# A change to a kernel

A Trainium2 kernel in Tile. Each change is traced through the code before it is run; then its result is given, and at the end why.

## The inputs

From the reference program:

~~~python
kernel_name = 'mk_gnn_resnorm_d4_gnn_r8_89de73'
~~~

The reference program's inputs, by name, type and shape:

~~~text
x: float32 [12500, 64]
src: int32 [200000]
dst: int32 [200000]
edge_type_33: int32 [200000]
edge_weight1: float32 [200000, 1]
L0_gnn_relation_emb: float32 [32, 64]
L1_gnn_msg_W: float32 [2, 64, 129]
L1_gnn_msg_b: float32 [2, 64]
L1_gnn_gru_Wih: float32 [2, 192, 64]
L1_gnn_gru_bih: float32 [2, 192]
L1_gnn_gru_Whh: float32 [2, 192, 64]
L1_gnn_gru_bhh: float32 [2, 192]
L2_gnn_W1_l: float32 [64, 16]
L2_gnn_b1: float32 [16]
L2_gnn_W1_r: float32 [64, 16]
L2_gnn_W2_l: float32 [16, 64]
L2_gnn_b2: float32 [64]
L2_gnn_W2_r: float32 [16, 64]
L3_gnn_W1_l: float32 [128, 64]
L3_gnn_b1: float32 [128]
L3_gnn_W1_r: float32 [128, 64]
L3_gnn_W2_l: float32 [64, 128]
L3_gnn_b2: float32 [64]
L3_gnn_W2_r: float32 [64, 128]
~~~

## The kernel

This version passes the check below. Parts that the changes do not touch are left out, as marked.

~~~python
from contextlib import ExitStack
import numpy as np
import concourse.bass as bass
import concourse.tile as tile
from concourse import mybir
from concourse.bass import ds
from concourse.masks import make_identity
from concourse._compat import with_exitstack
F32 = mybir.dt.float32
BF16 = mybir.dt.bfloat16
I32 = mybir.dt.int32
I16 = mybir.dt.int16
# ... lines 13 to 19 left out
P = 128
N = 12500
E = 200000
D = 64
NB = (N + P - 1) // P
# ... lines 25 to 28 left out
G = 7
# ... lines 30 to 43 left out
GN = 2 * P
NG = NB // 2
# ... lines 46 to 51 left out
HG = 7
# ... lines 53 to 62 left out
def general(ctx: ExitStack, tc: tile.TileContext, ins, out: bass.AP):
    nc = tc.nc
    vec, act, pool, pe = nc.vector, nc.scalar, nc.gpsimd, nc.tensor
    tt, ts, stt, copy = vec.tensor_tensor, vec.tensor_scalar, vec.scalar_tensor_tensor, vec.tensor_copy
    const = ctx.enter_context(tc.tile_pool(name="const", bufs=1))
    dram = ctx.enter_context(tc.tile_pool(name="dram", bufs=1, space=DRAM))
# ... lines 69 to 94 left out
    nc.sync.dma_start(out=t2_b, in_=ins["t2_b"].to_broadcast([P, D]))
# ... lines 96 to 99 left out
    with ExitStack() as st:
# ... lines 101 to 105 left out
        before = sp.tile([P, P], F32, name="before")
# ... lines 107 to 125 left out
        for key, other, meta, w, blk in (("src", "dst", meta_s, 4, blk_s), ("dst", "src", meta_d, 2, blk_d)):
# ... lines 127 to 160 left out
            tt(ge, tile_no.unsqueeze(2).to_broadcast([VP, VJ, NB]),
               end[:VP].unsqueeze(1).to_broadcast([VP, VJ, NB]), OP.is_ge)
# ... lines 163 to 167 left out
            slot = sp.tile([EP, EJ], F32, name="slot")
# ... lines 169 to 182 left out
            with tc.For_i(0, EJ, SCAT) as j:
# ... lines 184 to 188 left out
                for c in range(SCAT):
# ... lines 190 to 194 left out
                    done.append(s)
    keep = ctx.enter_context(tc.tile_pool(name="keep", bufs=1))
# ... lines 197 to 222 left out
    def gather(o, table, ix):
        pool.indirect_dma_start(out=o, out_offset=None, in_=table[:, :],
                                in_offset=bass.IndirectOffsetOnAxis(ap=ix, axis=0))
    def one_hot(o, col, width):
        n = col.shape[1]
        tt(o, iota_n[:, :width].unsqueeze(1).to_broadcast([P, n, width]),
           col.unsqueeze(2).to_broadcast([P, n, width]), OP.is_equal)
# ... lines 230 to 237 left out
    def add_to_blocks(ps, bt, v0, w):
        vals = blocks_of(bt, v0, DVE)
        for k in range(G):
            s = acc[:, ds(vals[k] * w, w)]
            i = tt(s, s, ps[:, k * w : (k + 1) * w], OP.add)
        used[DVE].append(i)
    def sum_rows(table, w, meta, mw, blk):
        vec.memset(acc[:, : NB * w], 0.0)
        with ExitStack() as st:
            wp = st.enter_context(tc.tile_pool(name="sum_w", bufs=4))
            pp = st.enter_context(tc.tile_pool(name="sum_p", bufs=4, space=PSUM))
            with tc.For_i(0, NT, TI) as i:
                used.clear()
                mt, bt, ix = load_tiles(wp, meta, mw, blk, i)
                for v0 in range(0, TI, G):
                    gt = wp.tile([P, G, w], F32, name="gt")
                    for k in range(G):
                        gather(gt[:, k, :], table, ix[:, v0 + k : v0 + k + 1])
                    oh = wp.tile([P, G, P], F32, name="oh")
                    one_hot(oh, mt[:, v0 : v0 + G, 1], P)
                    ps = pp.tile([P, G * w], F32, name="ps")
                    for k in range(G):
                        pe.matmul(ps[:, k * w : (k + 1) * w], oh[:, k, :], gt[:, k, :], start=True, stop=True)
                    add_to_blocks(ps, bt, v0, w)
    def layer_norm(cp, o, y):
# ... lines 263 to 266 left out
        tt(y, y, s.unsqueeze(2).to_broadcast([P, n, D]), OP.subtract)
# ... lines 268 to 273 left out
        tt(o, y, v.unsqueeze(2).to_broadcast([P, n, D]), OP.mult)
# ... lines 275 to 310 left out
    def edge_coefficients(cp, T, HS, RS, dots):
# ... lines 312 to 314 left out
        def both(a):
            return a.unsqueeze(1).to_broadcast([P, 2, SB])
# ... lines 317 to 464 left out
    def hyper_hop(table):
        w = D + 2
        vec.memset(acc, 0.0)
        with ExitStack() as st:
            wp = st.enter_context(tc.tile_pool(name="hop_w", bufs=2))
            cp = st.enter_context(tc.tile_pool(name="hop_c", bufs=1))
            pp = st.enter_context(tc.tile_pool(name="hop_p", bufs=1, space=PSUM))
            with tc.For_i(0, NT, TI) as i:
                used.clear()
                mt, bt, ix = load_tiles(wp, meta_s, 4, blk_s, i)
                for s0 in range(0, TI, SB):
                    T = wp.tile([P, SB, D + 2], F32, name="T")
                    HS = wp.tile([P, SB, HW], F32, name="HS")
                    RS = wp.tile([P, SB, D + 2], F32, name="RS")
# ... lines 479 to 481 left out
                    for g0 in range(0, SB, G):
                        v0, gs = s0 + g0, slice(g0, g0 + G)
                        for k in range(G):
                            gather(T[:, g0 + k, :], table, ix[:, v0 + k : v0 + k + 1])
# ... lines 486 to 505 left out
                        used[PE].append(m)
# ... lines 507 to 513 left out
                    for g0 in range(0, SB, G):
                        v0, gs = s0 + g0, slice(g0, g0 + G)
                        def wide(c):
                            return c[:, gs].unsqueeze(2).to_broadcast([P, G, D])
# ... lines 518 to 529 left out
                        ps = pp.tile([P, G * w], F32, name="ps", bufs=2)
                        for k in range(G):
                            pe.matmul(ps[:, k * w : (k + 1) * w], oh[:, g0 + k, :], msg[:, k, :],
                                      start=True, stop=True)
                        add_to_blocks(ps, bt, v0, w)
    for hop in range(2):
        hyper_hop(hyper_nodes())
        av = acc_of(D + 2)
        with tc.tile_pool(name="c1", bufs=2) as cp:
# ... lines 539 to 541 left out
            for c, cs in chunks():
                e = H[:, cs, 0:D]
                tt(e, av[:, cs, 0:D], d[:, cs].unsqueeze(2).to_broadcast([P, CH, D]), OP.mult)
# ... lines 545 to 551 left out
                tt(e, e, s.unsqueeze(2).to_broadcast([P, CH, D]), OP.mult)
# ... lines 553 to 563 left out
    for r in range(2):
# ... lines 565 to 569 left out
        with ExitStack() as st:
            wp = st.enter_context(tc.tile_pool(name="gru_w", bufs=2))
            pp = st.enter_context(tc.tile_pool(name="gru_p", bufs=1, space=PSUM))
            for b0, n in groups():
# ... lines 574 to 576 left out
                tt(u[:, :n, D:], cur[:, bs, 0:D], cur[:, bs, D + 1 : D + 2].to_broadcast([P, n, D]), OP.mult)
# ... lines 578 to 589 left out
                at = wp.tile([D + 1, GB, P], F32, name="at")
# ... lines 591 to 613 left out
    with ExitStack() as l2:
# ... lines 615 to 618 left out
        with ExitStack() as st:
            wp = st.enter_context(tc.tile_pool(name="s1_w", bufs=2))
            pp = st.enter_context(tc.tile_pool(name="s1_p", bufs=2, space=PSUM))
# ... lines 622 to 627 left out
                py = pp.tile([P, GB, 32], F32, name="py")
# ... lines 629 to 639 left out
        tt(h16, av[:, :, 0:16], dinv.unsqueeze(2).to_broadcast([P, NB, 16]), OP.mult)
# ... lines 641 to 646 left out
        tt(hc[:, :, 0:16], acc_of(16), dinv.unsqueeze(2).to_broadcast([P, NB, 16]), OP.mult)
        with ExitStack() as st:
            wp = st.enter_context(tc.tile_pool(name="s2_w", bufs=2))
            pp = st.enter_context(tc.tile_pool(name="s2_p", bufs=2, space=PSUM))
# ... lines 651 to 656 left out
                py = pp.tile([P, GB, D], F32, name="py")
# ... lines 658 to 667 left out
    with ExitStack() as st:
        wp = st.enter_context(tc.tile_pool(name="t_w", bufs=2))
        pp = st.enter_context(tc.tile_pool(name="t_p", bufs=2, space=PSUM))
        for b0, n in groups():
            bs = slice(b0, b0 + n)
            m = wp.tile([P, GB, D], F32, name="m")
            tt(m[:, :n, :], av[:, bs, :], dinv[:, bs].unsqueeze(2).to_broadcast([P, n, D]), OP.mult)
# ... lines 675 to 694 left out
            tt(H[:, bs, 0:D], pq[:, :n, D:], t2_b.unsqueeze(1).to_broadcast([P, n, D]), OP.add)
    sum_rows(table, D, meta_d, 2, blk_d)
    with tc.tile_pool(name="c3", bufs=2) as cp:
        for c, cs in chunks():
            t = cp.tile([P, CH, D], F32, name="t")
            tt(t, av[:, cs, :], dinv[:, cs].unsqueeze(2).to_broadcast([P, CH, D]), OP.mult)
# ... lines 701 to 717 left out
def fast(ctx: ExitStack, tc: tile.TileContext, ins, out: bass.AP, flag):
    nc = tc.nc
    vec, act, pool, pe = nc.vector, nc.scalar, nc.gpsimd, nc.tensor
    tt, ts, stt, copy = vec.tensor_tensor, vec.tensor_scalar, vec.scalar_tensor_tensor, vec.tensor_copy
    const = ctx.enter_context(tc.tile_pool(name="const", bufs=1))
    dram = ctx.enter_context(tc.tile_pool(name="dram", bufs=1, space=DRAM))
# ... lines 724 to 734 left out
    slc = const.tile([P, NG, NG], F16, name="slc")
# ... lines 736 to 738 left out
    d_rows = dram.tile([NG, NG, P], F16, name="d_rows")
    s_rows = dram.tile([NG, NG, P], F16, name="s_rows")
    l_code = dram.tile([EP * EJ], F32, name="l_code")
    l_pay = dram.tile([NPAY, EP * EJ], BF16, name="l_pay")
    with ExitStack() as st:
        sp = st.enter_context(tc.tile_pool(name="sort", bufs=1))
        begin = sp.tile([1, NG], I32, name="begin")
        with ExitStack() as pre:
            sw = pre.enter_context(tc.tile_pool(name="list", bufs=1))
# ... lines 748 to 762 left out
            at = sw.tile([1, NG], F32, name="at")
# ... lines 764 to 772 left out
            for f, k in ((0, "src"), (1, "dst")):
                lo = sw.tile([EP, EJ], I32, name=f"lo{f}")
                ts(lo, keys[k], GN - 1, None, OP.bitwise_and)
# ... lines 776 to 784 left out
        pp = st.enter_context(tc.tile_pool(name="bk_p", bufs=1, space=PSUM))
# ... lines 786 to 804 left out
        dlc = fixed("dlc", [P, NG, NG], F16)
# ... lines 806 to 808 left out
        for b in range(NG):
# ... lines 810 to 817 left out
            tt(og, iota_a, ga.unsqueeze(1).to_broadcast([P, GA, WC]), OP.is_equal)
# ... lines 819 to 836 left out
            while n > 1:
# ... lines 838 to 846 left out
            act.copy(rk, rank.unsqueeze(2).to_broadcast([P, WC, P]))
            lane = wp.tile([P, WC, P], BF16, name="lane")
            tt(lane, iota_l.unsqueeze(1).to_broadcast([P, WC, P]), rk, OP.is_equal)
            v = wp.tile([P, NPAY, NG, WC], BF16, name="v")
            vr = v.rearrange("p f a c -> p (f a) c")
            for f in range(NPAY):
                tt(v[:, f], og[:, 0:NG, :], pay[:, f, :].unsqueeze(1).to_broadcast([P, NG, WC]), OP.mult)
            po = pp.tile([P, 3, P], F32, name="po", bufs=2)
            for c in range(WC):
                for i, r in enumerate((0, 2 * NG, NPAY * NG - P)):
# ... lines 857 to 871 left out
            act.activation(slc[:, :, b], tr[:, 0, :], AF.Copy, bias=-1.0)
            act.activation(dlc[:, b, :], tr[:, 1, :], AF.Copy, bias=-1.0)
            act.copy(ws[:, :, k], tr[:, 2, :])
            if k == IG - 1:
                bs = slice(b + 1 - IG, b + 1)
                nc.sync.dma_start(out=wgt[:, :, bs], in_=ws)
                for i, r in enumerate((hr[:NG], hr[NG:], yr)):
                    nc.sync.dma_start(out=hop_rows[:, b // IG, i, :, :], in_=r)
                nc.sync.dma_start(out=d_rows[:, bs, :], in_=hr[NG:])
                nc.sync.dma_start(out=s_rows[bs, :, :].rearrange("b a p -> a b p"), in_=hr[:NG])
        nc.sync.dma_start(out=d_cols, in_=dlc)
# ... lines 883 to 913 left out
    def layer_norm(cp, o, y):
# ... lines 915 to 918 left out
        tt(y, y, s.unsqueeze(2).to_broadcast([P, n, D]), OP.subtract)
# ... lines 920 to 925 left out
        tt(o, y, v.unsqueeze(2).to_broadcast([P, n, D]), OP.mult)
# ... lines 927 to 931 left out
    hk = hops.enter_context(tc.tile_pool(name="hop_k", bufs=1))
    HE = slice(3, 3 + D)
    iota_r = hk.tile([P, GN, HG], F16, name="iota_r")
    pool.iota(iota_r, pattern=[[1, GN], [0, HG]], base=0, channel_multiplier=0, allow_small_or_imprecise_dtypes=True)
# ... lines 936 to 958 left out
        for at, by in ((NREL, NREL), (2 * NREL, NREL), (3 * NREL, 1000)):
# ... lines 960 to 962 left out
    def hyper_nodes(res):
        table = dram.tile([NP, TW], F32, name="tab_h", bufs=2)
        heads = dram.tile([NP, 3 * RW], BF16, name="heads", bufs=2)
        with tc.tile_pool(name="hn", bufs=2) as cp:
            H = cp.tile([P, NB, HN], F32, name="H", bufs=1)
            for c, cs in chunks():
                t = cp.tile([P, CH, D], F32, name="t")
                if res is None:
# ... lines 971 to 1004 left out
    def mean_direction(cp, o, t, cs):
        tt(o, t, dinv[:, cs].unsqueeze(2).to_broadcast([P, CH, D]), OP.mult)
# ... lines 1007 to 1013 left out
        tt(o, o, s.unsqueeze(2).to_broadcast([P, CH, D]), OP.mult)
    def in_order(todo):
        def part(a):
            return a.tensor.name, a.offset, a.offset + sum((n - 1) * s for s, n in a.ap[1:])
        def meet(xs, ys):
            return any(p[0] == q[0] and p[1] <= q[2] and q[1] <= p[2] for p in map(part, xs) for q in map(part, ys))
# ... lines 1020 to 1026 left out
        at, res = {}, []
        while len(res) < n:
# ... lines 1029 to 1032 left out
            res.append(todo[j][0:2])
        return res
    def edge_coefficients(cp, nn, hc, hd, t_tr):
# ... lines 1036 to 1038 left out
        def both(a):
            return a.unsqueeze(1).to_broadcast([P, 2, HT])
        def wait():
            todo.append([])
        def later(do, on_act=False):
            def record(out, *args, **kw):
                ins = [a for a in args if isinstance(a, bass.AP)]
                todo[-1].append((lambda: do(out, *args, **kw), on_act, [out], ins))
            return record
        tt, ts, stt = later(vec.tensor_tensor), later(vec.tensor_scalar), later(vec.scalar_tensor_tensor)
# ... lines 1049 to 1180 left out
    by_edge = dram.tile([NG * NS, P, GN, HG], BF16, name="by_edge")
    def hyper_hop(heads, extra, res, first):
        w = 3 * D + extra
        n_all = NG * NS
        with ExitStack() as st:
            wp = st.enter_context(tc.tile_pool(name="hop_w", bufs=2))
            cp = st.enter_context(tc.tile_pool(name="hop_c", bufs=1))
            pp = st.enter_context(tc.tile_pool(name="hop_p", bufs=2, space=PSUM))
            st.enter_context(tc.manual_schedule(engines={PE, DVE, mybir.EngineType.Activation, mybir.EngineType.Pool}))
            head, T, HS, RS, cols, coef, wx, mx, ps, gen, pm, oh = ({} for _ in range(12))
            def front(n):
                k, g = divmod(n, NS)
                if g == 0:
                    head[k] = wp.tile([P, 2, 3 * RW], BF16, name="hx")
                    nc.sync.dma_start(out=head[k], in_=rows(heads)[:, 2 * k : 2 * k + 2, :])
                    if extra:
                        wk = wp.tile([P, NG], F32, name="wk")
                        nc.sync.dma_start(out=wk, in_=wgt[:, k, :])
                        wx[k] = wp.tile([P, NG, 4], BF16, name="wx", bufs=4)
                        pool.tensor_copy(wx[k][:, :, 0], wk)
                        pool.tensor_tensor(wk, wk, wx[k][:, :, 0], OP.subtract)
                        pool.tensor_copy(wx[k][:, :, 1], wk)
                        pool.tensor_tensor(wx[k][:, :, 2], wk, wx[k][:, :, 1], OP.subtract)
                        pool.memset(wx[k][:, :, 3], 1.0)
                o = wp.tile([P, 5, HG, P], BF16, name="o", bufs=2 if first else 3)
                if first:
                    row = wp.tile([P, 3, HG, P], F16, name="row")
                    nc.sync.dma_start(out=row, in_=hop_rows[k : k + 1, g].rearrange(
                        "a f b p -> a (f b p)").to_broadcast([P, 3 * HG * P]))
                    ts(o[:, 0:2], row[:, 0:2], iota_p[:, 0:1], None, OP.is_equal)
                    ts(o[:, 2:4], row[:, 0:2], iota_p[:, 1:2], None, OP.is_equal)
                    ts(o[:, 4], row[:, 2], iota_f, None, OP.is_equal)
# ... lines 1213 to 1239 left out
            def dots(n):
                k, g = divmod(n, NS)
# ... lines 1242 to 1254 left out
                for i, o in enumerate((hd[:, 0, s], hd[:, 1, s], t_tr[:, s])):
                    vec.tensor_reduce(o, q[:, i], AX.X, OP.add)
                    yield
            def weigh_tails(n):
                k, g = divmod(n, NS)
                c = coef[k][1][:, g * HG : (g + 1) * HG].unsqueeze(2).to_broadcast([P, HG, D])
                tt(T[n][:, :, 3:], T[n][:, :, 3:], c, OP.mult)
                yield
            def weigh(n, rels):
                k, g = divmod(n, NS)
# ... lines 1265 to 1267 left out
            def add(n):
                pm[n] = pp.tile([P, HG, D], F32, name="pm")
                for i, x in enumerate((HS[n][:, :, 0:D], RS[n][:, :, 3:], T[n][:, :, 3:])):
# ... lines 1271 to 1279 left out
            def onehots(n):
                k, g = divmod(n, NS)
                s = slice(g * HG, (g + 1) * HG)
                if extra:
                    pool.tensor_copy(mx[n][:, :, 3 * D :], wx[k][:, s, :])
                oh[n] = wp.tile([P, GN, HG], BF16, name="oh", bufs=2 if first else 3)
                if first:
                    tt(oh[n], iota_r, slc[:, k, s].unsqueeze(1).to_broadcast([P, GN, HG]), OP.is_equal)
# ... lines 1288 to 1291 left out
            def scatter(n):
                k, g = divmod(n, NS)
                if g == 0:
                    ps[k] = pp.tile([P, 2, w], F32, name="ps", bufs=1)
                for t in range(HG):
                    for q in range(2):
                        pe.matmul(ps[k][:, q, :], oh[n][:, q * P : (q + 1) * P, t], mx[n][:, t, :],
                                  start=g + t + q == 0, stop=g * HG + t == HT - 1, skip_group_check=True)
                del mx[n], pm[n], oh[n]
            def finish(k):
                parts = wp.tile([P, 2, w], F32, name="parts", bufs=1)
                act.copy(parts, ps[k])
# ... lines 1304 to 1310 left out
                if extra:
# ... lines 1312 to 1318 left out
            def phases(k, waits, limit):
                todo, c = gen[k]
                n = 0
                while todo and n < limit:
                    if not todo[0]:
                        todo.pop(0)
# ... lines 1325 to 1331 left out
                    do, on_act = todo[0].pop(0)
                    if on_act:
                        behind.append(do)
# ... lines 1335 to 1344 left out
            for s in range(n_all + lag_m + 3):
# ... lines 1346 to 1348 left out
                def more():
                    if fr is not None:
                        next(fr, None)
# ... lines 1352 to 1355 left out
                if has(lag_w):
                    bulk.append(weigh_tails(s - lag_w))
                if has(lag_m):
                    bulk.append(onehots(s - lag_m))
                if has(lag_d):
                    bulk.append(dots(s - lag_d))
                if has(lag_m + 2) and (s - lag_m - 2) % NS == NS - 1:
                    bulk.append(finish((s - lag_m - 2) // NS))
                bulk = chain(*bulk)
                k, g = divmod(s - lag_d - NS, NS)
                if 0 <= k < NG and g < len(PLAN):
                    if g == 0:
                        gen[k] = edge_coefficients(cp, *cols[k])
                    for _ in phases(k, *PLAN[g]):
                        next(bulk, None)
                for _ in bulk:
                    pass
                more()
                if has(lag_m):
                    less(s - lag_m, 0)
                if has(lag_w):
                    weigh(s - lag_w, 0)
                if has(lag_m):
                    part(s - lag_m, 1)
                more()
                if has(lag_m):
                    less(s - lag_m, 1)
                if has(lag_w):
                    weigh(s - lag_w, 1)
                if has(lag_m):
                    part(s - lag_m, 2)
                for do in behind:
                    do()
                more()
                if has(lag_m + 1):
                    scatter(s - lag_m - 1)
                if has(lag_w):
                    add(s - lag_w)
            assert not (gen or pm or mx or HS)
    res = None
    for hop in range(2):
        table, heads = hyper_nodes(res)
        res = dram.tile([NP, D], F32, name="res", bufs=2)
        hyper_hop(heads, 0 if hop else 4, res, hop == 0)
        if hop == 0:
            ts(dinv, wc[:, :, 1], 1.0, None, OP.max)
            vec.reciprocal(dinv, dinv)
    hops.close()
    keep = ctx.enter_context(tc.tile_pool(name="keep", bufs=1))
    def weights(name, shape):
        t = keep.tile(shape, F32, name=f"w_{name}")
        nc.sync.dma_start(out=t, in_=ins[name])
        return t
    msg_e = keep.tile([P, 2, D], F32, name="msg_e")
    nc.sync.dma_start(out=msg_e, in_=ins["msg_e"].rearrange("t k f -> k t f"))
    msg_n = keep.tile([XW, 2, D], F32, name="msg_n")
    nc.sync.dma_start(out=msg_n, in_=ins["msg_n"].rearrange("t k f -> k t f"))
    gru_i = keep.tile([D + 1, 2, 3 * D], F32, name="gru_i")
    nc.sync.dma_start(out=gru_i, in_=ins["gru_i"].rearrange("t k f -> k t f"))
    gru_h = keep.tile([XW, 2, 3 * D], F32, name="gru_h")
    nc.sync.dma_start(out=gru_h, in_=ins["gru_h"].rearrange("t k f -> k t f"))
    s1_w = weights("s1", [XW, 32])
    s2_w = weights("s2", [33, D])
    t1_l = weights("t1_l", [D, P])
    t1_r = weights("t1_r", [XW, P])
    t2_w = weights("t2", [P, 2 * D])
    t2_b = keep.tile([P, D], F32, name="t2_b")
    nc.sync.dma_start(out=t2_b, in_=ins["t2_b"].to_broadcast([P, D]))
    X = keep.tile([P, NB, XW], F32, name="X")
    H = keep.tile([P, NB, XW], F32, name="H")
    hc, xr = H[:, :, 0:33], H[:, :, 33:49]
    tabs = [keep.tile([P, NB, 3 * D], BF16, name=f"xs{i}") for i in range(2)]
    at_t = [keep.tile([D + 1, 2, P], F32, name=f"at{i}") for i in range(2)]
    for t in at_t:
        vec.memset(t[D : D + 1], 1.0)
    PG = 2 * HG
    iota_r = keep.tile([P, GN, PG], F16, name="iota_r")
    pool.iota(iota_r, pattern=[[1, GN], [0, PG]], base=0, channel_multiplier=0, allow_small_or_imprecise_dtypes=True)
    dlc = keep.tile([P, NG, NG], F16, name="dlc")
    nc.sync.dma_start(out=dlc, in_=d_cols)
    with tc.tile_pool(name="c1", bufs=2) as cp:
        for c, cs in chunks():
            t = cp.tile([P, CH, D], F32, name="t")
            load_x(t, c)
            e1 = cp.tile([P, CH, D], F32, name="e1")
            nc.sync.dma_start(out=e1, in_=rows(table)[:, cs, 3:])
            r = cp.tile([P, CH, D], F32, name="r")
            nc.sync.dma_start(out=r, in_=rows(res)[:, cs, :])
            e = cp.tile([P, CH, D], F32, name="e")
            mean_direction(cp, e, r, cs)
            stt(e, e1, 0.5, e, OP.mult, OP.add)
            stt(e, t, 0.25, e, OP.mult, OP.add)
            tt(t, t, e, OP.add)
            layer_norm(cp, X[:, cs, 0:D], t)
            split(cp, tabs[0][:, cs, :], X[:, cs, 0:D], D)
    copy(X[:, :, D : D + 2], wc)
    vec.memset(X[:, :, D + 2 : XW], 1.0)
    copy(H[:, :, D:XW], X[:, :, D:XW])
# ... lines 1454 to 1526 stand in the diff
            scatter(*pend.pop(0))
    def total(o, ps, w):
        vec.tensor_reduce(o, ps[:, :, 0 : 3 * w].rearrange("p h (i d) -> p h d i", i=3), AX.X, OP.add)
        yield
    def norm(o, y):
        s = wp.tile([P, 2], F32, name="n_s")
        vec.tensor_reduce(s, y, AX.X, OP.add)
        yield
        ts(s, s, 1.0 / D, None, OP.mult)
        yield
        tt(y, y, s.unsqueeze(2).to_broadcast([P, 2, D]), OP.subtract)
        yield
        q = wp.tile([P, 2, D], F32, name="n_q")
        act.activation(q, y, AF.Square)
        yield
        v = wp.tile([P, 2], F32, name="n_v")
        vec.tensor_reduce(v, q, AX.X, OP.add)
        yield
        act.activation(v, v, AF.Sqrt, bias=eps, scale=1.0 / D)
        yield
        vec.reciprocal(v, v)
        yield
        tt(o, y, v.unsqueeze(2).to_broadcast([P, 2, D]), OP.mult)
        yield
    def parts_of(o, x, w):
        act.copy(o[:, :, 0:w], x)
        yield
        r = wp.tile([P, 2, D], F32, name="sp_r")[:, :, :w]
        tt(r, x, o[:, :, 0:w], OP.subtract)
        yield
        act.copy(o[:, :, w : 2 * w], r)
        yield
        tt(o[:, :, 2 * w : 3 * w], r, o[:, :, w : 2 * w], OP.subtract)
        yield
    def pair(k):
        return slice(2 * k, 2 * k + 2)
    def mean(o, t, k):
        tt(o, t, dinv[:, pair(k)].unsqueeze(2).to_broadcast([P, 2, t.shape[2]]), OP.mult)
    def gru_node(r):
        cur = X if r == 0 else H
        def node(k, ps):
            bs = pair(k)
            u = wp.tile([P, 2, 2 * D], F32, name="u")
            yield from total(u[:, :, 0:D], ps, D)
            tt(u[:, :, D:], cur[:, bs, 0:D], cur[:, bs, D + 1 : D + 2].to_broadcast([P, 2, D]), OP.mult)
            yield
            pu = bank("n0", 1, [P, 4, P])
            for b in range(2):
                pe.transpose(pu[:, b, :], u[:, b, :], ident)
                pe.transpose(pu[:XW, 2 + b, :], cur[:, 2 * k + b, 0:XW], ident)
            yield
            ut = wp.tile([P, 2, P], F32, name="fa")
            act.copy(ut, pu[:, 0:2, :])
            vt = wp.tile([P, 2, P], F32, name="fb")[:XW]
            act.copy(vt, pu[:XW, 2:4, :])
            yield
            pa = bank("n1", 1, [D, 2, P])
            pe.matmul(pa, msg_e[:, r, :], ut, start=True, stop=False)
            pe.matmul(pa, msg_n[:, r, :], vt, start=False, stop=True)
            yield
            at = at_t[k % 2]
            act.copy(at[:D], pa)
            yield
            pg = bank("n2", 1, [P, 2, 4 * D])
            for b in range(2):
                pe.matmul(pg[:, b, 0 : 2 * D], at[:, b, :], gru_i[:, r, 0 : 2 * D], start=True, stop=False)
                pe.matmul(pg[:, b, 0 : 2 * D], vt[:, b, :], gru_h[:, r, 0 : 2 * D], start=False, stop=True)
                pe.matmul(pg[:, b, 2 * D : 3 * D], at[:, b, :], gru_i[:, r, 2 * D :], start=True, stop=True)
                pe.matmul(pg[:, b, 3 * D :], vt[:, b, :], gru_h[:, r, 2 * D :], start=True, stop=True)
                yield
            rz = wp.tile([P, 2, 2 * D], F32, name="rz")
            act.activation(rz, pg[:, :, 0 : 2 * D], AF.Sigmoid)
            yield
            c = wp.tile([P, 2, D], F32, name="c")
            tt(c, rz[:, :, 0:D], pg[:, :, 3 * D :], OP.mult)
            yield
            tt(c, c, pg[:, :, 2 * D : 3 * D], OP.add)
            yield
            act.activation(c, c, AF.Tanh)
            yield
# ... lines 1607 to 1611 left out
            if r == 0:
                tt(H[:, bs, 0:D], y, c, OP.add)
                yield
                yield from parts_of(tabs[1][:, bs, :], H[:, bs, 0:D], D)
# ... lines 1616 to 1621 left out
            pv = bank("n0", 1, [P, 2, P])
# ... lines 1623 to 1628 left out
            py = bank("n1", 1, [P, 2, 32])
# ... lines 1630 to 1636 left out
            vec.memset(tabs[0][:, bs, 48:49], 1.0)
            yield from parts_of(tabs[0][:, bs, :], hc[:, bs, 0:16], 16)
        return node
    def first_mean(k, ps):
        bs = pair(k)
        d = dinv[:, bs]
        ts(d, ps[:, :, 48], 1.0, None, OP.max)
        yield
        vec.reciprocal(d, d)
        t = wp.tile([P, 2, 16], F32, name="m16")
        yield from total(t, ps, 16)
        mean(t, t, k)
        yield
        tt(t, t, xr[:, bs, :], OP.add)
        yield
        h16 = hc[:, bs, 16:32]
        vec.tensor_relu(h16, t)
        yield
        yield from parts_of(tabs[1][:, bs, :], h16, 16)
    def second_mean(k, ps):
        bs = pair(k)
        t = wp.tile([P, 2, 16], F32, name="m16")
        yield from total(t, ps, 16)
        mean(hc[:, bs, 0:16], t, k)
        yield
        pv = bank("n0", 1, [P, 2, P])
        for b in range(2):
            pe.transpose(pv[:33, b, :], hc[:, 2 * k + b, :], ident)
        yield
        vt = wp.tile([P, 2, P], F32, name="fb")[:33]
        act.copy(vt, pv[:33])
        yield
        py = bank("n1", 1, [P, 2, D])
        for b in range(2):
            pe.matmul(py[:, b, :], vt[:, b, :], s2_w, start=True, stop=True)
        yield
        y = wp.tile([P, 2, D], F32, name="y")
        tt(y, X[:, bs, 0:D], py, OP.add)
        yield
        yield from norm(X[:, bs, 0:D], y)
        yield from parts_of(tabs[0][:, bs, :], X[:, bs, 0:D], D)
    def third_mean(k, ps):
        bs = pair(k)
        t = wp.tile([P, 2, D], F32, name="y")
        yield from total(t, ps, D)
        mean(t, t, k)
        yield
        pu = bank("n0", 1, [P, 4, P])
        for b in range(2):
            pe.transpose(pu[:D, b, :], t[:, b, :], ident)
            pe.transpose(pu[:XW, 2 + b, :], X[:, 2 * k + b, :], ident)
        yield
        mt = wp.tile([P, 2, P], F32, name="fa")[:D]
        act.copy(mt, pu[:D, 0:2, :])
        vt = wp.tile([P, 2, P], F32, name="fb")[:XW]
        act.copy(vt, pu[:XW, 2:4, :])
        yield
        ph = bank("n1", 1, [P, 2, P])
        pe.matmul(ph, t1_l, mt, start=True, stop=False)
        pe.matmul(ph, t1_r, vt, start=False, stop=True)
        yield
        ht = wp.tile([P, 2, P], F32, name="fc")
        act.activation(ht, ph, AF.Relu)
        yield
        pq = bank("n2", 1, [P, 2, P])
        for b in range(2):
            pe.matmul(pq[:, b, :], ht[:, b, :], t2_w, start=True, stop=True)
        yield
        q = wp.tile([P, 2, D], F32, name="q")
        act.copy(q, pq[:, :, 0:D])
        tt(H[:, bs, 0:D], pq[:, :, D:], t2_b.unsqueeze(1).to_broadcast([P, 2, D]), OP.add)
        yield
        yield from parts_of(tabs[1][:, bs, :], q, D)
    def last_mean(k, ps):
        bs = pair(k)
        t = wp.tile([P, 2, D], F32, name="y")
        yield from total(t, ps, D)
        mean(t, t, k)
        yield
        tt(t, t, H[:, bs, 0:D], OP.add)
        yield
        tt(t, t, X[:, bs, 0:D], OP.add)
        yield
        o = wp.tile([P, 2, D], F32, name="o_out")
        yield from norm(o, t)
        if k < NG - 1:
            nc.sync.dma_start(out=o_rows[:, bs, :], in_=o)
# ... lines 1724 to 1736 stand in the diff
    rel = f["L0_gnn_relation_emb"]
    msg_w, msg_b = f["L1_gnn_msg_W"], f["L1_gnn_msg_b"]
    rnds = msg_w.shape[0]
    swap = lambda a: np.swapaxes(a, 1, 2)
    return {
        "x": f["x"],
        "src": f["src"].reshape(EP, EJ),
        "dst": f["dst"].reshape(EP, EJ),
        "etype": f["edge_type_33"].reshape(EP, EJ),
        "eweight": f["edge_weight1"].reshape(EP, EJ),
        "rel": np.concatenate([rel[-1:], rel]),
        "msg_e": swap(msg_w[:, :, : 2 * D]),
        "msg_n": np.concatenate([zeros(rnds, D, D), swap(msg_w[:, :, 2 * D :]), msg_b[:, None, :], zeros(rnds, 1, D)], 1),
        "gru_i": np.concatenate([swap(f["L1_gnn_gru_Wih"]), f["L1_gnn_gru_bih"][:, None, :]], 1),
        "gru_h": np.concatenate([swap(f["L1_gnn_gru_Whh"]), zeros(rnds, 2, 3 * D), f["L1_gnn_gru_bhh"][:, None, :]], 1),
        "s1": np.concatenate([
            np.concatenate([f["L2_gnn_W1_l"], f["L2_gnn_W1_r"]], 1), zeros(2, 32),
            np.concatenate([zeros(1, 16), f["L2_gnn_b1"][None]], 1)]),
        "s2": np.concatenate([f["L2_gnn_W2_l"], f["L2_gnn_W2_r"], f["L2_gnn_b2"][None]]),
        "t1_l": f["L3_gnn_W1_l"].T,
        "t1_r": np.concatenate([f["L3_gnn_W1_r"].T, zeros(2, P), f["L3_gnn_b1"][None]]),
        "t2": np.concatenate([f["L3_gnn_W2_l"].T, f["L3_gnn_W2_r"].T], 1),
        "t2_b": f["L3_gnn_b2"][None],
    }
def kernel(**inputs):
    import concourse.bacc as _bacc
    from concourse.bass_utils import run_bass_kernel_spmd as _run
    nc = _bacc.Bacc("TRN2", target_bir_lowering=False, num_devices=1)
    arrays, ins = {}, {}
    for name, a in _layout(inputs).items():
        a = np.ascontiguousarray(a)
        arrays[f"in_{name}_dram"] = a
        ins[name] = nc.dram_tensor(f"in_{name}_dram", a.shape, mybir.dt.from_np(a.dtype), kind="ExternalInput").ap()
    out = nc.dram_tensor("out_0_dram", (N, D), F32, kind="ExternalOutput").ap()
    with tile.TileContext(nc) as tc:
        tile_gnn_stack(tc, ins, out)
    r = _run(nc, [arrays], core_ids=[0])
    return r.results[0]["out_0_dram"]
~~~

## The check

Each version is built for the chip and then run in the instruction-level simulator with its race detector on. The run must end, and the outputs must be finite and agree with the reference within bounds. A version can fail by a data race, a semaphore race, a deadlock, NaN or inf, wrong values, a read of memory that it has not written, or a refusal by the build. The simulator fills memory that was never written with NaN and refuses most reads of bytes that still belong to an earlier tile. Tile gives a tile its slot at its first write; tiles of one tag take their slots in the order in which the code first writes them, while other ready work may be reordered; a deadlock over slots is found when the kernel is built.

## Change 1, to the kernel above

~~~diff
--- before.py
+++ after.py
@@ -1454,73 +1454,76 @@
     wp = ctx.enter_context(tc.tile_pool(name="pass_w", bufs=2))
     pp = ctx.enter_context(tc.tile_pool(name="pass_p", bufs=1, space=PSUM))
     ctx.enter_context(tc.manual_schedule(engines={PE, DVE, mybir.EngineType.Activation, mybir.EngineType.Pool}))
+    APART = 2
     queue = []
     def bank(name, bufs, shape):
         n = int(np.prod(shape[1:]))
         t = pp.tile([P, 512], F32, name=name, bufs=bufs)[: shape[0], :n]
         return t if len(shape) == 2 else t.rearrange("p (a b) -> p a b", a=shape[1])
-    def advance(n):
-        while queue and n > 0:
-            if next(queue[0][2], queue) is queue:
-                queue.pop(0)
-            else:
-                n -= 1
-    def sum_pass(no, xs, g_rows, s_cols, w, node, rate, extra=0):
+    clock = [0]
+    def piece(e):
+        if next(e[3], queue) is queue:
+            queue.remove(e)
+    def tick():
+        clock[0] += 1
+        for e in list(queue):
+            if (clock[0] - e[2]) % APART == 0:
+                piece(e)
+    def sum_pass(no, xs, g_rows, s_cols, w, node, extra=0):
         wx = 3 * w + extra
         nj = min(HG, 512 // wx)
-        steps = [(k, j0, min(PG, NG - j0)) for k in range(NG) for j0 in range(0, NG, PG)]
-        pend, ps = [], {}
-        def prepare(k, j0, n):
+        all_tiles = NG * NG
+        rows_flat = g_rows.rearrange("k j p -> (k j p)")
+        cols_flat = s_cols.rearrange("p k j -> p (k j)")
+        steps = [(t, min(PG, all_tiles - t)) for t in range(0, all_tiles, PG)]
+        pend, ps, ready = [], {}, []
+        def prepare(t0, n):
             row = wp.tile([P, PG, P], F16, name="row")
-            nc.sync.dma_start(out=row[:, :n, :], in_=g_rows[k : k + 1, j0 : j0 + n, :].rearrange(
-                "o g p -> o (g p)").to_broadcast([P, n * P]))
+            nc.sync.dma_start(out=row[:, :n, :], in_=rows_flat[t0 * P : (t0 + n) * P].unsqueeze(0).to_broadcast([P, n * P]))
             o = wp.tile([P, 2, PG, P], BF16, name="o")
             s = wp.tile([P, GN, PG], BF16, name="s")
             ready.append((o, s))
             for q in range(2):
                 ts(o[:, q, :n, :], row[:, :n, :], iota_p[:, q : q + 1], None, OP.is_equal)
                 yield
-            tt(s[:, :, :n], iota_r[:, :, :n], s_cols[:, k, j0 : j0 + n].unsqueeze(1).to_broadcast([P, GN, n]),
+            tt(s[:, :, :n], iota_r[:, :, :n], cols_flat[:, t0 : t0 + n].unsqueeze(1).to_broadcast([P, GN, n]),
                OP.is_equal)
             yield
-        def gather(k, js, o):
+        def gather(js, o, prep):
             pg = bank("pg", 3, [P, nj, wx])
-            for t, (j, jo) in enumerate(js):
+            for t, (k, j, jo) in enumerate(js):
+                while queue and queue[0][0] < no and queue[0][1] <= j:
+                    for e in list(queue):
+                        piece(e)
                 for q in range(2):
                     pe.matmul(pg[:, t, :], o[:, q, jo, :], xs[:, 2 * j + q, 0:wx], start=q == 0, stop=q == 1)
+                if t % 2 or len(js) == 1:
+                    if t != 3:
+                        next(prep, None)
+                    tick()
             gb = wp.tile([P, 6 * D], BF16, name="gb", bufs=4)[:, : nj * wx].rearrange("p (a b) -> p a b", a=nj)
             act.copy(gb[:, : len(js), :], pg[:, : len(js), :])
             return gb
-        def scatter(k, js, s, gb):
-            if js[0][0] == 0:
-                ps[k] = bank("ps", 2, [P, 2, wx])
-            for t, (j, jo) in enumerate(js):
+        def scatter(js, s, gb):
+            for t, (k, j, jo) in enumerate(js):
+                if j == 0:
+                    ps[k] = bank("ps", 2, [P, 2, wx])
                 for h in range(2):
                     pe.matmul(ps[k][:, h, :], s[:, h * P : (h + 1) * P, jo], gb[:, t, :],
                               start=j + h == 0, stop=j == NG - 1, skip_group_check=True)
-                if (t + 1) * rate // len(js) > t * rate // len(js):
-                    advance((t + 1) * rate // len(js) - t * rate // len(js))
-            if js[-1][0] == NG - 1:
-                queue.append((no, k, node(k, ps.pop(k))))
-        ready = []
+                if j == NG - 1:
+                    queue.append((no, k, clock[0], node(k, ps.pop(k))))
         for _ in prepare(*steps[0]):
             pass
-        for i, (k, j0, n) in enumerate(steps):
+        for i, (t0, n) in enumerate(steps):
             o, s = ready.pop(0)
             prep = prepare(*steps[i + 1]) if i + 1 < len(steps) else iter(())
-            units = [range(t, min(t + nj, n)) for t in range(0, n, nj)]
-            for u in units:
-                js = [(j0 + t, t) for t in u]
-                while queue and queue[0][0] < no and queue[0][1] <= js[-1][0]:
-                    advance(1)
-                gb = gather(k, js, o)
-                pend.append((k, js, s, gb))
-                for _ in range(-(-3 // len(units))):
-                    next(prep, None)
-                if len(pend) > 2:
+            for u in range(0, n, nj):
+                js = [(*divmod(t0 + t, NG), t) for t in range(u, min(u + nj, n))]
+                gb = gather(js, o, prep)
+                pend.append((js, s, gb))
+                if len(pend) > (2 if nj == 2 else 1):
                     scatter(*pend.pop(0))
-                if len(queue) > 1:
-                    advance(rate)
             for _ in prep:
                 pass
         while pend:
@@ -1724,13 +1727,15 @@
         else:
             nc.sync.dma_start(out=o_rows[:, 2 * k, :], in_=o[:, 0, :])
             nc.sync.dma_start(out=out[(NB - 1) * P :, :], in_=o[:LAST, 1, :])
-    sum_pass(0, tabs[0], d_rows, slc, D, gru_node(0), 1)
-    sum_pass(1, tabs[1], d_rows, slc, D, gru_node(1), 2)
-    sum_pass(2, tabs[0], s_rows, dlc, 16, first_mean, 2, extra=1)
-    sum_pass(3, tabs[1], s_rows, dlc, 16, second_mean, 4)
-    sum_pass(4, tabs[0], s_rows, dlc, D, third_mean, 1)
-    sum_pass(5, tabs[1], s_rows, dlc, D, last_mean, 1)
-    advance(1 << 20)
+    sum_pass(0, tabs[0], d_rows, slc, D, gru_node(0))
+    sum_pass(1, tabs[1], d_rows, slc, D, gru_node(1))
+    sum_pass(2, tabs[0], s_rows, dlc, 16, first_mean, extra=1)
+    sum_pass(3, tabs[1], s_rows, dlc, 16, second_mean)
+    sum_pass(4, tabs[0], s_rows, dlc, D, third_mean)
+    sum_pass(5, tabs[1], s_rows, dlc, D, last_mean)
+    while queue:
+        for e in list(queue):
+            piece(e)
 def _layout(i):
     f = {k: np.asarray(v) for k, v in i.items()}
     zeros = lambda *s: np.zeros(s, np.float32)
~~~

### Trace

1. Hunks in order.
- First part of hunk one: `APART`, `clock`, `piece` and `tick` replace `advance`. All queued node generators now progress together, each one piece every second tick. Tags touched: `n0`, `n1`, `n2` (one bank each) and the two-slot `pass_w` tags.
- `sum_pass`: the (k, j) grid is flattened to 2401 tiles in steps of 14. `rows_flat` and `cols_flat` index `row` and `s`.
- `gather`: takes (k, j, jo), runs forced pieces, `next(prep)` and `tick`. Bank `pg`.
- `scatter`: opens `ps[k]` at j == 0 and queues the node at j == 48.
- Main loop: pend depth is 2 for nj == 2, else 1; slots of `gb`, `o`, `s`.
- Hunk two: the rate arguments are dropped and a final drain loop is added.

2. Flat indices. NB = 98, so NG = 49, and NG*NG = 2401 = 171*14 + 7. The first step is t0 = 0, n = 14. Step 3 (t0 = 42) covers k = 0, j = 42..48, then k = 1, j = 0..6. The last step has t0 = 2394, n = 7, ending at exactly 2401. `d_rows` is [NG, NG, P], so (k j p) is contiguous and tile t starts at t*P. `slc` and `dlc` are [P, NG, NG], so columns k*49+j match `divmod(t0 + t, NG)`. The DMA source is [P, n*P] into `row[:, :n, :]`, the shape relation of the removed line. Indices hold.

3. PSUM space. pg 3 + ps 2 + n0, n1, n2 = 8 banks, unchanged. For w = 64, wx = 192, nj = 2, 384 fp32 columns; for extra=1, wx = 49, nj = 7, 343 columns. Both fit 512, and `gb` (384) holds both.

4. Does a unit spanning two k values spoil accumulation? `ps[k]` and `ps[k+1]` are separate banks. In one bank, `start=j + h == 0` is true only for the first matmul. The Trainium skill's PSUM page states that this clears the whole bank's written bits, so h = 1's first matmul overwrites. Repeated starts in `pg` clear bits, not the already completed neighbour's data. Numerics keep their order.

5. Is `s` rewritten while a pending scatter needs it? It has two slots, so s(i+1) reuses s(i-1).
- nj = 2: seven units per step. After gather i.0 unit (i-1).5 is scattered; after gather i.1, (i-1).6. `prepare` yields twice before its `tt(s...)`, which is therefore the third `next(prep)`, inside gather i.2. It comes later.
- nj = 7: two units per step. t = 1 and t = 5 advance prep (t = 3 is skipped), so i.0 runs pieces 1 and 2; (i-1).1 is scattered after i.0; the `s` write comes in i.1.

`o(i-1)` is last used in step i-1, before o(i+1)'s first write. `gb` needs at most three live tiles of four.

6. Can `ps` block? Two slots: ps[k+2] first writes about 24 ticks (21 for the narrow passes) after node k is queued, while node k reads its bank in pieces 1 or 2, within 4 ticks. At pass change, node 48 of the old pass must be done before the new ps[1]. The gather of (0, 48) forces `queue[0][1] <= j`, so every old node has finished by then.

7. Does a gather read a table block not yet written? Pending units are flushed at pass end, so all 49 nodes are queued in k order. Before block j is read, the `while queue and queue[0][0] < no ...` loop drains nodes up to j. `list(queue)` is a copy, so `queue.remove(e)` is safe.

8. The real question: can two live nodes cross on a one-slot bank? If node B writes `n0` between node A's write and A's ACT read, PE waits for ACT's read, and ACT may have an earlier `gb` copy that waits for PE matmuls behind B's write. That would be a cycle, so spacing decides.

9. Wide-pass spacing: one tick per two-tile unit. Node k's unit is floor((49k+48)/2): 24, 48, 73, a lag of 24 or 25 ticks, i.e. 12 or 12.5 pieces. Two nodes apart is 49 ticks, 24.5 pieces. Narrow passes: ticks at t = 1, 3, 5, so 21 per 49 tiles, lag 10.5 pieces.
- third_mean: n0 in pieces 3–4, n1 5–6, n2 7–8, 12 working pieces. With lag 12 nothing crosses.
- second_mean: n0 3–4, n1 5–6, once each; lag 10.5 clears it.
- gru_node: n0 3–4, n1 5–6, n2 written 7–8, read 9–11. A successor's n2 write falls at A's 19. Clear.

10. gru_node(1) uses n0 and n1 a second time. Lines 1607–1611, 1616–1621, 1623–1628 and 1630–1636 are left out, so their exact piece numbers cannot be fixed from print. The dangerous values can, at the lags of step 9: the successor writes n0 at A's 15 or 15.5 and n1 at 17 or 17.5; the next writes n0 at 27.5 and n1 at 29.5. A crossing would require A's second write and read to straddle one of these. Nothing printed shows that, and no fault can be rested on unseen yields.

11. Two-slot tags: `y` in last_mean lives through pieces 1–12, with the successor's first write at 13. `n_s`, `n_q`, `n_v` and `sp_r` live under nine pieces. `fa`, `fb`, `c`, `rz` and `u` are short beside a lag of 10 to 12. Within a pass, `at_t[k % 2]` is read in pieces 7–8 and rewritten two nodes later, about 24 pieces on.

12. Do forced rounds or the final drain break spacing? Each round gives every entry exactly one piece, oldest first, so a lag of 24.5 becomes 24 or 25 and 12.5 becomes 12 or 13. The printed uses stay apart. The last `while queue` empties everything, the output DMAs included.

13. Engine legality: no new operation kind. GpSimd gains no PSUM operand, and DVE and ACT operands keep their shapes. No call to `advance` or use of `rate` remains in the printed text.

14. Weighing. The riskiest new access is a younger node's write to single-slot `n0` or `n1` while an older one is unfinished. For printed nodes it is closed by `if (clock[0] - e[2]) % APART == 0:` with 21 to 25 ticks between appends. The residual risk is a deadlock in gru_node(1)'s hidden tail. The forecast is that this version passes.

Verdict before the run: it passes the check (chance of passing: 77 in 100).

### Result

The version passed the check. It also gave the right result on a Trainium2 chip.

## Why change 1 passed

A near version deadlocked:

~~~text
DeadlockException: Deadlock detected!
Tile row_168944 (needed by I-168945, InstDMACopy from kernel.py::1482) is waiting for a slot of tag 'row' (without tag= or offset=, a tile's tag is its name) of pool 'pass_w' (bufs=2); all of that tag's slots are held by row_168797, row_168872.
Tile s_168672 (needed by I-168723, InstTensorTensor from kernel.py::1489) is waiting for a slot of tag 's' (without tag= or offset=, a tile's tag is its name) of pool 'pass_w' (bufs=2); all of that tag's slots are held by s_168495, s_168584.
If the tiles on a line above must be live at the same time, raise bufs= for their tag or give some of them another tag.
[cut]
~~~

From that version to this one:

~~~diff
--- before.py
+++ after.py
@@ -1499,5 +1499,6 @@
                     pe.matmul(pg[:, t, :], o[:, q, jo, :], xs[:, 2 * j + q, 0:wx], start=q == 0, stop=q == 1)
                 if t % 2 or len(js) == 1:
-                    next(prep, None)
+                    if t != 3:
+                        next(prep, None)
                     tick()
             gb = wp.tile([P, 6 * D], BF16, name="gb", bufs=4)[:, : nj * wx].rearrange("p (a b) -> p a b", a=nj)
~~~

The easiest place to break was tag `s`, with two slots in `pass_w`. In the narrow passes (`nj` = 7) a 14-tile step has two units. When gather i.0 is emitted, `pend` still holds unit (i-1).1, whose scatter follows that gather. So s(i-1) and s(i) hold both slots.

`prepare` writes `s` in its third piece. In the near version `next(prep, None)` runs at t = 1, 3 and 5, so s(i+1) is first written inside gather i.0, before that scatter. With `if t != 3:` only t = 1 and 5 advance it. The third piece moves to i.1, after the scatter.

The message matches: `s_168672`, needed by I-168723, an InstTensorTensor, waits while `s_168495` and `s_168584` hold the tag. `row_168944` is likely downstream, since the readers of the two rows that hold its slots queue on the stalled vector engine. The closing link is not named. Likely PE, before the scatter, meets node work that needs vector work behind the stalled write, for instance from a forced round.

The wide passes reach only t = 0 and 1 and do not change. The rule, a slot at first write and two slots for `s`, comes from the code, the stated slot rule and the message.

The trace in hindsight. The forecast was right. Step 5 decided it: "(i-1).1 is scattered after i.0; the `s` write comes in i.1", with "(t = 3 is skipped)". That is the protection whose removal deadlocked the near version. Step 14 put the main risk on `n0` and `n1`, but the near run broke on `s`, which step 5 had already closed.

Recounted: 171*14 + 7 = 2401; widths 384 and 343; 21 narrow ticks per 49 tiles; wide lags 24 or 25 up to node 47. The lags in steps 9, 11 and 14 are false for node 48: the closing `while pend:` queues it with no further tick, 23 ticks after node 47 in a wide pass and 18 in a narrow one, which is 11.5 or 9 pieces. The printed bank uses stay apart at these lags too. Step 10 gives one order only: a crossing also comes when the successor's write and read straddle A's second write.

Steps 10 and 11 rest partly on left-out lines of `gru_node`. The pass settles their doubt for the checker, and the stated right result on a chip supports it there, for these inputs.

To carry over. When prefetch pieces are interleaved with delayed consumers in a manually scheduled loop, find, for each unit width, the unit that first writes the next buffer, and check that the last consumer of the slot it reuses is emitted earlier.
